# A change to a kernel

A Trainium2 kernel in raw Bass. Each change is traced through the code before it is run; then its result is given, and at the end why.

## The inputs

From the reference program:

~~~python
kernel_name = 'mk_xattn_ffn_d1_seqx_r2_26bdc1'
~~~

The reference program's inputs, by name, type and shape:

~~~text
x: float32 [8, 224, 512]
ctx_1024: float32 [8, 750, 512]
L0_xattn_wq: float32 [512, 512]
L0_xattn_bq: float32 [512]
L0_xattn_wk: float32 [512, 512]
L0_xattn_bk: float32 [512]
L0_xattn_wv: float32 [512, 512]
L0_xattn_bv: float32 [512]
L0_xattn_wo: float32 [512, 512]
L0_xattn_bo: float32 [512]
L0_ffn_w_gate: float32 [1408, 512]
L0_ffn_w_up: float32 [1408, 512]
L0_ffn_w_down: float32 [512, 1408]
~~~

## The kernel

This version passes the check below. Parts that the changes do not touch are left out, as marked.

~~~python
from contextlib import ExitStack
import concourse.bass as bass
from concourse import mybir
F32 = mybir.dt.float32
F32R = mybir.dt.float32r
ALU = mybir.AluOpType
ACT = mybir.ActivationFunctionType
AX = mybir.AxisListType
P = 128
B, SQ, D = 8, 224, 512
SK = 750
H = 16
DK = D // H
KC = D // P
HG = P // DK
G = H // HG
UNITS = B * G
QT = SQ // 2
KH = 376
K_HALVES = ((0, KH), (KH, SK - KH))
CH = 125
NCH = SK // CH
# ... lines 23 to 25 left out
NT = B * SQ // P
SLICES = ((0, 512), (512, 512), (1024, 384))
W_ITEMS = 3 * FC
W_BATCH = (W_ITEMS - 1) // B
W_GROUPS = [(2 * (c0 // P) + part * (width // P), 2 * (c0 // P) + (part + 1) * (width // P))
# ... lines 31 to 36 left out
SCORE_SCALE = float(DK) ** -0.5
# ... lines 38 to 40 left out
def wait(eng, sem, value):
    if not isinstance(value, int) or value > 0:
        eng.wait_ge(sem, value)
# ... lines 44 to 47 left out
        first, last = n == 0, n == len(parts) - 1
# ... lines 49 to 52 left out
class Quantiser:
# ... lines 54 to 67 left out
    def scales(self, dve, n, slot, src, width, again=False):
        nb = width // BLK
        s = self.scale[:, slot, 0:nb]
        wait(dve, self.value_ready, n if again else n - 1)
        self.nc.vector.tensor_reduce(self.bmax[:, slot, 0:nb], by_block(src), axis=AX.X, op=ALU.max,
                                     apply_absolute_value=True).then_inc(self.bmax_ready, 1)
        wait(dve, self.bmax_ready, n + 1)
        self.nc.vector.tensor_scalar(s, self.bmax[:, slot, 0:nb], 1.0 / 6.0, TINY, ALU.mult, ALU.max
                                     ).then_inc(self.scale_ready, 1)
        wait(dve, self.scale_ready, n + 1)
        self.nc.vector.reciprocal(self.inv[:, slot, 0:nb], s).then_inc(self.inv_ready, 1)
        wait(dve, self.inv_ready, n + 1)
        self.nc.vector.tensor_scalar(self.ninv[:, slot, 0:nb], self.inv[:, slot, 0:nb], -DOWN, None,
                                     ALU.mult).then_inc(self.ninv_ready, 1)
    def ratios(self, pool, n, slot, src, width):
        wait(pool, self.ninv_ready, n + 1)
        wait(pool, self.value_ready, n)
        self.nc.gpsimd.tensor_tensor(by_block(self.code[:, 0:width]), by_block(src),
                                     self.wide(self.ninv, slot, width // BLK), ALU.mult
                                     ).then_inc(self.ratio_ready, 1)
    def magnitudes(self, act, n, width):
        wait(act, self.ratio_ready, n + 1)
        self.nc.scalar.activation(self.mag[:, 0:width], self.code[:, 0:width], ACT.Abs, scale=STEP
                                  ).then_inc(self.mag_ready, 1)
    def codes(self, dve, n, width):
        code, mag = self.code[:, 0:width], self.mag[:, 0:width]
        wait(dve, self.mag_ready, n + 1)
        self.nc.vector.scalar_tensor_tensor(out=code, in0=mag, scalar=FLOOR, in1=code, op0=ALU.max,
                                            op1=ALU.add).then_inc(self.sum_ready, 1)
        wait(dve, self.sum_ready, n + 1)
        self.nc.vector.scalar_tensor_tensor(out=code, in0=mag, scalar=FLOOR, in1=code, op0=ALU.max,
                                            op1=ALU.subtract).then_inc(self.code_ready, 1)
    def values(self, pool, n, slot, dst, width):
        wait(pool, self.code_ready, n + 1)
        self.nc.gpsimd.tensor_tensor(by_block(dst), by_block(self.code[:, 0:width]),
                                     self.wide(self.scale, slot, width // BLK), ALU.mult
                                     ).then_inc(self.value_ready, 1)
def make_identity(pool, identity, ready):
    pool.memset(identity[:, :], 0.0).then_inc(ready, 1)
    pool.wait_ge(ready, 1)
    pool.affine_select(out=identity[:, :], in_=identity[:, :], compare_op=ALU.not_equal, fill=1.0,
                       base=0, pattern=[[-1, P]], channel_multiplier=1).then_inc(ready, 1)
def prepare(nc, x, wqT, bq, wkT, wvT, w_items, wk_hi, wk_lo, wv_hi, wv_lo, q_s, w_s, kstack, qstack,
            ctxT, ctx_raw):
    with ExitStack() as ctx:
# ... lines 113 to 120 left out
        xt, xn = sb("xt", [QT, X_SLOTS, 2, D]), sb("xn", [QT, 2, 2, D])
        st, mv = sb("st", [QT, 2, 6]), sb("mv", [QT, 2, 2])
        std, rstd = sb("std", [QT, 2]), sb("rstd", [QT, 2])
        xT_hi, xT_lo = sb("xT_hi", [P, 2, KC, SQ], F32R), sb("xT_lo", [P, 2, KC, SQ], F32R)
        qst_hi, qst_lo = sb("qst_hi", [P, 2, G, SQ], F32R), sb("qst_lo", [P, 2, G, SQ], F32R)
        identity = sb("identity0", [P, P])
# ... lines 127 to 147 left out
        def _(sp):
            xv = x.rearrange("(b t p) d -> b p t d", t=2, p=QT)
            def load_x(b):
                wait(sp, xn_ready, 2 * (b - X_SLOTS + 1))
# ... lines 152 to 163 left out
            for b in range(B):
                if b + X_SLOTS < B:
# ... lines 166 to 174 left out
            for k in range(2):
                sp.wait_ge(q_stored[k], 16 * B)
        @block.gpsimd
        def _(pool):
            make_identity(pool, identity, identity_ready)
# ... lines 180 to 189 left out
        def _(act):
# ... lines 191 to 193 left out
            def x_hi(b):
                for t in range(2):
                    act.wait_ge(xT_done, 2 * b + t + 1)
                    nc.scalar.activation(xT_hi[:, b % 2, :, t * QT:(t + 1) * QT],
                                         t_banks[t][:, 0:KC * QT].rearrange("p (c q) -> p c q", c=KC),
                                         ACT.Copy).then_inc(xT_hi_ready, 1)
            def weight_hi(k, hi):
                act.wait_ge(w_loaded[k], 16)
                nc.scalar.activation(hi[:, :, :], wraw[:, k], ACT.Copy).then_inc(w_hi_ready, 1)
            norm(0)
            for c in range(KC):
                act.wait_ge(wq_loaded[c], 16)
                nc.scalar.activation(wq_hi[:, c], wraw[:, 0, c], ACT.Copy).then_inc(wq_hi_ready, 1)
# ... lines 207 to 209 left out
            for b in range(B):
                if b + 2 < B:
                    norm(b + 2)
                if b + 1 < B:
                    x_hi(b + 1)
                for g in range(G):
                    act.wait_ge(q_done, G * b + g + 1)
                    if g == 0:
                        wait(act, q_stored[b % 2], 32 * (b // 2))
                    nc.scalar.activation(qst_hi[:, b % 2, g, :], q_banks[g][:, 0:SQ], ACT.Identity,
# ... lines 220 to 225 left out
            nc.scalar.activation(w_T[:, :, :], w_bank[:, :].rearrange("p (c q) -> p c q", c=KC), ACT.Copy
                                 ).then_inc(item_copied, 1)
        @block.vector
        def _(dve):
            def norm(b):
                s = b % X_SLOTS
                dve.wait_ge(x_loaded[s], 16 * (b // X_SLOTS + 1))
                wait(dve, xn_ready, 2 * b)
# ... lines 234 to 242 left out
                nc.vector.reciprocal(rstd[:, :], std[:, :]).then_inc(rstd_ready, 1)
                dve.wait_ge(rstd_ready, b + 1)
                wait(dve, xT_done, 2 * (b - 1))
                for t in range(2):
                    nc.vector.tensor_scalar(xn[:, b % 2, t, :], xt[:, s, t, :], mv[:, t, 0:1],
                                            rstd[:, t:t + 1], ALU.subtract, ALU.mult
                                            ).then_inc(xn_ready, 1)
            def x_lo(b):
                for t in range(2):
                    dve.wait_ge(xT_hi_ready, 2 * b + t + 1)
                    s = slice(t * QT, (t + 1) * QT)
                    nc.vector.tensor_tensor(
                        xT_lo[:, b % 2, :, s],
                        t_banks[t][:, 0:KC * QT].rearrange("p (c q) -> p c q", c=KC),
# ... lines 257 to 268 left out
            for b in range(B):
                if b + 2 < B:
                    norm(b + 2)
                if b + 1 < B:
                    x_lo(b + 1)
                for g in range(G):
                    dve.wait_ge(q_hi_ready, G * b + g + 1)
                    nc.vector.scalar_tensor_tensor(
                        out=qst_lo[:, b % 2, g, :], in0=q_banks[g][:, 0:SQ], scalar=bq_sb[:, g:g + 1],
# ... lines 278 to 287 left out
        def _(pe):
            def turn_x(b):
                for t in range(2):
                    pe.wait_ge(xn_ready, 2 * b + t + 1)
                    wait(pe, xT_lo_ready, 2 * b + t - 1)
                    for c in range(KC):
                        last = nc.tensor.transpose(t_banks[t][:, c * QT:(c + 1) * QT],
                                                   xn[:, b % 2, t, c * P:(c + 1) * P],
                                                   identity[0:QT, 0:QT])
# ... lines 297 to 299 left out
            for b in range(B):
                if 1 < b + 1 < B:
# ... lines 302 to 305 left out
                for g in range(G):
                    wait(pe, q_lo_ready, G * (b - 1) + g + 1)
                    split_products(nc, q_banks[g][:, 0:SQ], [
# ... lines 309 to 313 left out
            pe.wait_ge(quant.value_ready, 1)
            for c in range(KC):
                last = nc.tensor.transpose(w_bank[:, c * P:(c + 1) * P], wt[:, c * P:(c + 1) * P],
                                           identity[:, :])
            last.then_inc(item_T, 1)
EARLY = 3
NORM_AT = (3, 4, 4, 4)
def has_early(g, last):
    return not last or g + 2 < G
def unit_plan(g, last):
    pieces = {0: [("K", 0), ("V", 0), ("K", 1), ("V", 1), ("V", 2), ("V", 3), ("V", 4), ("V", 5)],
              1: [("K", 0), ("K", 1), ("T", 0), ("T", 1)],
              2: [("K", 0), ("K", 1), ("T", 2), ("T", 3)],
              3: [("K", 0), ("K", 1)]}[g]
    if last and g > 0:
        pieces = [p for p in pieces if p[0] != "K"]
    next_unit = not (last and g == G - 1)
    fills = [("fill", n, kind, k, quarter) for n, (kind, k) in enumerate(pieces)
             for quarter in range(1 if kind == "T" else KC)]
    maxima = [("max", h, t) for h in range(HG) for t in range(2)][EARLY:] if next_unit else []
    main = []
    for h in range(HG):
        for c in range(NCH // 2):
            if c < 2 - h % 2:
                main += maxima[:1]
                maxima = maxima[1:]
            main.append(("scores", h, c))
            if (h, c) == (HG - 1, 1) and next_unit:
# ... lines 342 to 348 stand in the diff
        plan.append(op)
        if op[0] in ("max", "scores"):
            plan += fills[slot * len(fills) // slots:(slot + 1) * len(fills) // slots]
            slot += 1
    return plan + main[end:], pieces
def attend(nc, ctxT, bk, q_s, w_items, w_s, att_s, wk_hi, wk_lo, wv_hi, wv_lo, kstack, qstack,
           ctx_raw, woT, early_w, wo_raw, wo_loaded, ffw_loaded):
    with ExitStack() as ctx:
        def sb(name, shape, dt=F32):
            return ctx.enter_context(nc.sbuf_tensor(name, shape, dt))
        def sem(name):
            return ctx.enter_context(nc.semaphore(name))
        ctx_hi, ctx_lo = sb("ctx_hi", [P, KC, SK], F32R), sb("ctx_lo", [P, KC, SK], F32R)
        kT_hi, kT_lo = sb("kT_hi", [P, 2, SK], F32R), sb("kT_lo", [P, 2, SK], F32R)
        bk_sb = sb("bk_sb", [P, G])
        v_sb = sb("v_sb", [CH, NCH, D])
        probs = sb("probs", [CH, HG, NCH * SQ])
        half_sum = sb("half_sum", [CH, HG, 3 * SQ])
        ones = sb("ones", [CH, DK])
        identity = sb("identity1", [P, P])
        mx, neg = sb("mx", [QT, 2 * HG]), sb("neg", [QT, 4 * HG])
        neg_hi = sb("neg_hi", [QT, 2 * HG], F32R)
        mrow = sb("mrow", [4 * HG, QT], F32R)
        rsum = sb("rsum", [P, SQ])
        att = sb("att", [P, 2, SQ])
        wt = sb("wt1", [P, W_BATCH, 512])
        w_T = sb("w_T1", [P, 2, KC, P])
        quant = Quantiser(nc, sb, sem, "w", 512, 2)
# ... lines 377 to 382 stand in the diff
        ctx_loaded, ctx_hi_ready = sem("ctx_loaded"), sem("ctx_hi_ready")
        ctx_lo_even, ctx_lo_odd = sem("ctx_lo_even"), sem("ctx_lo_odd")
        piece_done, k_hi_ready, k_split, v_ready = (sem("piece_done"), sem("k_hi_ready"),
                                                    sem("k_split"), sem("v_ready"))
        k_stacked = [sem(f"k_stacked{i}") for i in range(G)]
        first_k_stacked = [sem(f"first_k_stacked{j}") for j in range(HG)]
        q_stacked = [sem(f"q_stacked{i}") for i in range(G)]
        m_stacked = [sem(f"m_stacked{i}") for i in range(G)]
        tile_done, max_ready = sem("tile_done"), sem("max_ready")
        neg_hi_ready, neg_copied, neg_ready = sem("neg_hi_ready"), sem("neg_copied"), sem("neg_ready")
        mT_done, mrow_ready = sem("mT_done"), sem("mrow_ready")
        scores_done, probs_ready, sums_ready = sem("scores_done"), sem("probs_ready"), sem("sums_ready")
        pv_done, rsum_ready, att_ready = sem("pv_done"), sem("rsum_ready"), sem("att_ready")
        att_stored = [sem("att_stored0"), sem("att_stored1")]
        items_loaded, wT_ready = sem("items_loaded"), sem("wT_ready")
        wT_stored = [sem("wT_stored0"), sem("wT_stored1")]
        K_DMAS, Q_DMAS, M_DMAS = 3 * HG, 3, 2
# ... lines 400 to 405 stand in the diff
            before = sum(len(plans[i, last][1]) for i in range(g))
            a_batch = sum(len(plans[i, False][1]) for i in range(G))
            return b * a_batch + (FIRST_PIECES + before + n)
        def batches(fori, batch):
            batch(0, False)
            with fori(1, B - 1) as b:
                batch(b, False)
            batch(B - 1, True)
        block = ctx.enter_context(nc.Block())
        @block.sync
        def _(sp):
            ctx_v = ctxT.rearrange("b (c p) s -> b p c s", p=P)
            sp.dma_start(bk_sb[:, :], bk).then_inc(bk_loaded, 16)
            def load_q(b, g):
                for r, hl in enumerate((0, 1, 0)):
                    src = q_s[hl, bass.ds(b, 1), g * P:(g + 1) * P, :].rearrange(
                        "b (j i) q -> i (b j) q", i=DK)
                    sp.dma_start(qstack[r * DK:(r + 1) * DK, g, :, :].bitcast(F32), src
                                 ).then_inc(q_stacked[g], 16)
            def stack_k(g, by_head=None):
                for j in range(HG):
                    for r, part in enumerate((kT_hi, kT_hi, kT_lo)):
                        sp.dma_start(kstack[r * DK:(r + 1) * DK, g, j, :].bitcast(F32),
                                     part[j * DK:(j + 1) * DK, g % 2, :].bitcast(F32)
                                     ).then_inc(by_head[j] if by_head else k_stacked[g], 16)
            def stack_m(g):
                for r in range(2):
                    dst = qstack[96 + r:97 + r, g, :, :].rearrange("o h (t q) -> o (h t) q", t=2)
                    sp.dma_start(dst.bitcast(F32), mrow[2 * HG * r:2 * HG * (r + 1), :].bitcast(F32)
                                 ).then_inc(m_stacked[g], 16)
            def load_items(b):
                sp.dma_start(wt[:, :, :], w_items[bass.ds(b * W_BATCH + 1, W_BATCH)].rearrange(
                    "n p c -> p n c")).then_inc(items_loaded, 16)
            def load_early(g):
                if g == 0:
                    sp.wait_ge(ctx_lo_even, 2 * B)
                    sp.wait_ge(ctx_lo_odd, 2 * B)
                    sp.dma_start(wo_raw, woT.rearrange("(c p) n -> p c n", p=P)
                                 ).then_inc(wo_loaded, 16)
                    sp.wait_ge(k_split, 2 * UNITS)
                    sp.wait_ge(v_ready, NCH * B)
                else:
                    for k in (2 * g - 2, 2 * g - 1) if g < G - 1 else ():
                        first, end = W_GROUPS[k]
                        sp.dma_start(early_w[:, first:end].bitcast(F32),
                                     w_s[first:end].rearrange("n p c q -> p n c q")
                                     ).then_inc(ffw_loaded[k], 16)
            def store_att(bb, g, ready):
                sp.wait_ge(att_ready, ready)
                sp.dma_start(att_s[g * P:(g + 1) * P, bass.ds(bb, SQ)], att[:, g % 2, :]
                             ).then_inc(att_stored[g % 2], 16)
            load_items(0)
            for V in range(AHEAD):
                load_q(0, V)
            for V in range(AHEAD):
                if V == AHEAD - 1:
                    sp.wait_ge(mrow_ready, 1)
                    stack_m(0)
                sp.wait_ge(k_split, 2 * V + 2)
                stack_k(V, first_k_stacked if V == 0 else None)
            def batch(b, last):
                snap = (lambda v: v) if isinstance(b, int) else sp.snap
                next_b = snap(b + 1)
                items_used = snap(b * W_BATCH + W_BATCH)
                v = [{"scores": snap(b * (12 * G) + 12 * g), "att": snap(b * G + g),
                      "k": snap(b * (2 * G) + (2 * (g + AHEAD) + 2)), "m": snap(b * G + (g + 2)),
                      "wT": [snap(b * W_BATCH + k + 1) for k in (2 * g - 2, 2 * g - 1)]}
# ... lines 473 to 479 left out
                for g in range(G):
                    with_k = ("K", 0) in plans[g, last][1]
                    bb, gg = (b, g + AHEAD) if g == 0 else (next_b, g - 1)
                    if with_k:
                        wait(sp, scores_done, v[g]["scores"])
                        load_q(bb, gg)
                    if g > 0:
                        store_att(b * SQ, g - 1, v[g]["att"])
                    elif not isinstance(b, int) or b > 0:
                        store_att((b - 1) * SQ, G - 1, v[g]["att"])
                    for n, k in enumerate(k for kind, k in plans[g, last][1] if kind == "T"):
                        sp.wait_ge(wT_ready, v[g]["wT"][n])
                        sp.dma_start(w_s[bass.ds(b * W_BATCH + (k + 1), 1)].rearrange("n p c q -> p (n c) q"),
                                     w_T[:, k % 2]).then_inc(wT_stored[k % 2], 16)
                    if g == 2 and not last:
                        sp.wait_ge(wT_ready, items_used)
                        load_items(next_b)
                    if not (last and g == G - 1):
                        sp.wait_ge(mrow_ready, v[g]["m"])
                        stack_m((g + 1) % G)
                    if with_k:
                        sp.wait_ge(k_split, v[g]["k"])
# ... lines 502 to 505 left out
            store_att((B - 1) * SQ, G - 1, UNITS)
            for k in range(2):
                sp.wait_ge(att_stored[k], 16 * UNITS // 2)
                sp.wait_ge(wT_stored[k], 16 * B * W_BATCH // 2)
        @block.gpsimd
        def _(pool):
            pool.memset(ones[:, :], 1.0).then_inc(ones_ready, 1)
            pool.wait_ge(ones_ready, 1)
            make_identity(pool, identity, const_ready)
# ... lines 515 to 520 left out
            def half_sums(b, g, h):
                pool.wait_ge(probs_ready, b * 48 + (12 * g + 3 * h + 3))
                nc.gpsimd.tensor_tensor(half_sum[:, h, :], probs[:, h, 0:3 * SQ],
                                        probs[:, h, 3 * SQ:6 * SQ], ALU.add).then_inc(sums_ready, 1)
            pool.wait_ge(const_ready, 2)
            split_ctx(0)
            def batch(b, last):
                for g in range(G):
                    for h in range(HG):
                        k = h - 1 if g == 0 else W_BATCH - 1
                        if k >= 0 and (g == 0 or g == 1 and h == 0):
                            quant.values(pool, b * W_BATCH + k, k % 2, wt[:, k, :], 512)
                        if g == 0:
                            quant.ratios(pool, b * W_BATCH + h, h % 2, wt[:, h, :], 512)
                        if h == 0:
                            wait(pool, pv_done, b * G + g)
                        half_sums(b, g, h)
                    if g == 0 and not last:
                        split_ctx(b + 1)
            batches(pool.Fori, batch)
        @block.scalar
        def _(act):
            def split_ctx(b):
                wait(act, ctx_loaded, b * 16)
                for c in range(KC):
                    nc.scalar.activation(ctx_hi[:, c, :], ctx_raw[:, c, :], ACT.Copy
                                         ).then_inc(ctx_hi_ready, 1)
            def k_hi(g, bank, hh):
                k0, keys = K_HALVES[hh]
                nc.scalar.activation(kT_hi[:, g % 2, k0:k0 + keys], side_banks[bank][:, 0:keys], ACT.Identity,
# ... lines 551 to 557 stand in the diff
            for V in range(AHEAD):
                if V >= 2:
                    for j in range(HG):
                        act.wait_ge(first_k_stacked[j], 16 * K_DMAS // HG)
                for hh in range(2):
                    act.wait_ge(piece_done, 2 * V + hh + 1)
                    k_hi(V, hh, hh)
            row_of_maxima(0)
            def batch(b, last):
                for g in range(G):
                    plan, pieces = plans[g, last]
                    for op, *at in plan:
                        if op == "scores":
                            h, cp = at
                            if cp == 0:
                                wait(act, sums_ready, b * 16 + (4 * (g - 1) + h + 1))
                            act.wait_ge(scores_done, b * 48 + (12 * g + 3 * h + cp + 1))
                            nc.scalar.activation(probs[:, h, 2 * cp * SQ:2 * (cp + 1) * SQ],
                                                 score_banks[(3 * h + cp) % 2][0:CH, 0:2 * SQ],
                                                 ACT.Exp, scale=SCORE_SCALE).then_inc(probs_ready, 1)
                        elif op == "fill":
                            n, kind, k, quarter = at
                            if kind == "T" or quarter < KC - 1:
                                continue
                            act.wait_ge(piece_done, piece_number(b, g, n, last) + 1)
                            if kind == "K":
# ... lines 584 to 592 stand in the diff
                        elif op == "turn":
                            act.wait_ge(m_stacked[g], b * (16 * M_DMAS) + 16 * M_DMAS)
                            row_of_maxima(b * G + (g + 1))
                    if g == 0 and not last:
                        act.wait_ge(piece_done, piece_number(b, 1, 0, last))
                        split_ctx(b + 1)
            batches(act.Fori, batch)
        @block.vector
        def _(dve):
            def split_ctx(b):
                for c in (1, 3):
                    dve.wait_ge(ctx_hi_ready, b * KC + (c + 1))
                    nc.vector.tensor_tensor(ctx_lo[:, c, :], ctx_raw[:, c, :],
                                            ctx_hi[:, c, :].bitcast(F32), ALU.subtract
                                            ).then_inc(ctx_lo_odd, 1)
            def maximum(V, h, t):
                if h == 0 and t == 0:
                    wait(dve, neg_ready, V)
                dve.wait_ge(tile_done, V * (2 * HG) + (2 * h + t + 1))
                nc.vector.reduce_max(mx[:, 2 * h + t:2 * h + t + 1], max_banks[0:QT, t, :, 0:KH],
                                     AX.XY).then_inc(max_ready, 1)
            def early_maxima(V):
                for n in range(EARLY):
                    maximum(V, *divmod(n, 2))
            def negate(V):
                dve.wait_ge(max_ready, V * (2 * HG) + 2 * HG)
                wait(dve, mT_done, V)
                nc.vector.tensor_scalar(neg_hi[:, :], mx[:, :], -1.0, None, ALU.mult
                                        ).then_inc(neg_hi_ready, 1)
                dve.wait_ge(neg_hi_ready, V + 1)
                nc.vector.tensor_copy(neg[:, 0:2 * HG], neg_hi[:, :].bitcast(F32)
                                      ).then_inc(neg_copied, 1)
                dve.wait_ge(neg_copied, V + 1)
                nc.vector.scalar_tensor_tensor(out=neg[:, 2 * HG:4 * HG], in0=mx[:, :], scalar=-1.0,
                                               in1=neg_hi[:, :].bitcast(F32), op0=ALU.mult,
                                               op1=ALU.subtract).then_inc(neg_ready, 1)
            def k_lo(g, bank, hh, count):
                dve.wait_ge(k_hi_ready, count)
                k0, keys = K_HALVES[hh]
                nc.vector.scalar_tensor_tensor(out=kT_lo[:, g % 2, k0:k0 + keys],
                                               in0=side_banks[bank][:, 0:keys],
# ... lines 634 to 646 stand in the diff
            for V in range(AHEAD - 1):
                for hh in range(2):
                    k_lo(V, hh, hh, 2 * V + hh + 1)
            V = AHEAD - 1
            for h in range(HG):
                for t in range(2):
                    maximum(0, h, t)
                if h % 2:
                    k_lo(V, h // 2, h // 2, 2 * V + h // 2 + 1)
            negate(0)
            early_maxima(1)
            def batch(b, last):
# ... lines 659 to 671 stand in the diff
                                negate(b * G + (g + 1))
# ... lines 673 to 685 stand in the diff
                            k = h - 1 if g == 0 else W_BATCH - 1
                            if k >= 0 and (g == 0 or g == 1 and h == 0):
                                quant.codes(dve, b * W_BATCH + k, 512)
                            if g == 0:
                                if h == 0:
                                    dve.wait_ge(items_loaded, b * 16 + 16)
                                quant.scales(dve, b * W_BATCH + h, h % 2, wt[:, h, :], 512)
                    if has_early(g, last):
                        early_maxima(b * G + (g + 2))
# ... lines 695 to 701 stand in the diff
                wait(pe, max_ready, V * (2 * HG) + (2 * h + t - 1))
                for s, k0 in enumerate((0, SK - KH)):
                    last = nc.tensor.matmul(max_banks[0:QT, t, s, 0:KH],
                                            qstack[0:96, g, h, t * QT:(t + 1) * QT],
                                            kstack[0:96, g, h, k0:k0 + KH], start=True, stop=True)
                last.then_inc(tile_done, 1)
            def early_max_scores(V, g, k_count, q_count, n):
                if n == 0:
                    pe.wait_ge(k_stacked[g], k_count)
                    pe.wait_ge(q_stacked[g], q_count)
                if n < EARLY:
                    max_scores(V, g, *divmod(n, 2))
            def scores(b, g, h, cp):
                wait(pe, probs_ready, b * 48 + (12 * g + 3 * h + cp - 1))
                for k in range(2):
                    c = 2 * cp + k
                    last = nc.tensor.matmul(score_banks[(3 * h + cp) % 2][0:CH, k * SQ:(k + 1) * SQ],
                                            kstack[:, g, h, c * CH:(c + 1) * CH], qstack[:, g, h, :],
                                            start=True, stop=True)
                last.then_inc(scores_done, 1)
            def context_ready(b, c):
                pe.wait_ge((ctx_lo_even, ctx_lo_odd)[c % 2], b * 2 + (c // 2 + 1))
            def project_k(g, bank, hh, c):
                k0, keys = K_HALVES[hh]
                return split_products(nc, side_banks[bank][:, 0:keys], [
                    (wk_hi[:, c, g * P:(g + 1) * P], wk_lo[:, c, g * P:(g + 1) * P],
                     ctx_hi[:, c, k0:k0 + keys], ctx_lo[:, c, k0:k0 + keys])],
                    start=c == 0, stop=c == KC - 1)
            def project_v(n, bank, c):
                s = slice(n * CH, (n + 1) * CH)
                return split_products(nc, side_banks[bank][0:CH, :], [
                    (ctx_hi[:, c, s], ctx_lo[:, c, s], wv_hi[:, c, :], wv_lo[:, c, :])],
# ... lines 734 to 740 stand in the diff
                if c == 0:
                    wait(pe, k_split, 2 * V + hh - 1)
                if V == 0 and hh == 0:
                    context_ready(0, c)
                mm = project_k(V, hh, hh, c)
                if c == KC - 1:
                    mm.then_inc(piece_done, 1)
            for V in range(AHEAD - 1):
                for hh in range(2):
                    for c in range(KC):
                        first_keys(V, hh, c)
            pe.wait_ge(q_stacked[0], 16 * Q_DMAS)
            for h in range(HG):
                pe.wait_ge(first_k_stacked[h], 16 * K_DMAS // HG)
# ... lines 755 to 768 stand in the diff
                        elif op == "scores":
                            h, cp = at
                            if h == 0 and cp == 0:
                                pe.wait_ge(m_stacked[g], b * (16 * M_DMAS) + 16 * M_DMAS)
# ... lines 773 to 779 stand in the diff
                                if k == 0 and g == 1:
                                    context_ready(b + 1, quarter)
                                last_mm = project_k((g + AHEAD) % G, bank, k, quarter)
                                left[bank] = (k_split, b * 8 + (2 * (g + AHEAD) + k + 1))
                            elif kind == "V":
                                last_mm = project_v(k, bank, quarter)
                                left[bank] = (v_ready, b * NCH + (k + 1))
                            else:
                                pe.wait_ge(quant.value_ready, b * W_BATCH + (k + 1))
                                for c in range(KC):
                                    last_mm = nc.tensor.transpose(
                                        side_banks[bank][:, c * P:(c + 1) * P],
                                        wt[:, k, c * P:(c + 1) * P], identity[:, :])
                                left[bank] = (wT_ready, b * W_BATCH + (k + 1))
# ... lines 794 to 802 stand in the diff
                        if c == 0:
                            pe.wait_ge(probs_ready, b * 48 + (12 * g + 11))
                        elif c == NCH - 2:
                            pe.wait_ge(probs_ready, b * 48 + (12 * g + 12))
                        if has_early(g, last):
                            nb, ng = divmod(g + 2, G)
# ... lines 809 to 822 stand in the diff
            batches(pe.Fori, batch)
def feed_forward(nc, x, bo, bv, att_s, w_s, x2_s, out, early_w, raw_buf, wo_raw, wo_loaded, w_loaded):
    with ExitStack() as ctx:
        def sb(name, shape, dt=F32):
            return ctx.enter_context(nc.sbuf_tensor(name, shape, dt))
        def sem(name):
            return ctx.enter_context(nc.semaphore(name))
        w_hi = sb("w_hi", [P, W_ITEMS, KC, P], F32R)
        late_lo = sb("late_lo", [P, W_ITEMS - EARLY_ITEMS, KC, P], F32R)
        wo_hi, wo_lo = sb("wo_hi", [P, KC, D], F32R), sb("wo_lo", [P, KC, D], F32R)
        bv_sb, bo_sb = sb("bv_sb", [P, KC]), sb("bo_sb", [P, D])
        xb = sb("xb", [P, D])
        att_hi, att_lo = sb("att_hi", [P, KC, P], F32R), sb("att_lo", [P, KC, P], F32R)
        x2, x2r, y = sb("x2", [P, D]), sb("x2r", [P, D]), sb("y", [P, D])
        hbuf = raw_buf[:, 0:2 * FF].rearrange("p (a n) -> p a n", a=2)
        sil = sb("sil", [P, 2, 512])
        yT_hi, yT_lo = sb("yT_hi", [P, KC, P], F32R), sb("yT_lo", [P, KC, P], F32R)
        hT_hi, hT_lo = sb("hT_hi", [P, FC, P], F32R), sb("hT_lo", [P, FC, P], F32R)
        st, mv, std, rstd = sb("st2", [P, 6]), sb("mv2", [P, 2]), sb("std2", [P, 1]), sb("rstd2", [P, 1])
        identity = sb("identity2", [P, P])
        quant = Quantiser(nc, sb, sem, "h", FF, 2)
        gu_banks = ctx.enter_context(nc.psum_tensor("gu_banks", [P, 2, 2, 512], F32))
        o_bank = ctx.enter_context(nc.psum_tensor("o_bank", [P, 512], F32))
        t_banks = [ctx.enter_context(nc.psum_tensor(f"t_bank{i}", [P, 512], F32)) for i in range(2)]
        d_bank = ctx.enter_context(nc.psum_tensor("d_bank", [P, 512], F32))
        identity_ready = sem("identity_ready2")
        bv_loaded, bo_loaded = sem("bv_loaded"), sem("bo_loaded")
        wo_hi_ready, wo_lo_ready = sem("wo_hi_ready"), sem("wo_lo_ready")
        w_hi_ready, w_lo_ready = sem("ffw_hi_ready"), sem("ffw_lo_ready")
# ... lines 852 to 861 left out
        def lo_items(first, end):
            if end <= EARLY_ITEMS:
                return early_w[:, first:end]
            return late_lo[:, first - EARLY_ITEMS:end - EARLY_ITEMS]
# ... lines 866 to 897 left out
        def _(sp):
            def load_weights(k):
                first, end = W_GROUPS[k]
                sp.dma_start(lo_items(first, end).bitcast(F32),
                             w_s[first:end].rearrange("n p c q -> p n c q")
# ... lines 903 to 912 left out
            def step(i, par):
# ... lines 914 to 928 left out
                if has_d(i):
                    sp.wait_ge(x2_stored, x2_rows_stored)
                    wait(sp, out_stored, out_bytes)
# ... lines 932 to 941 left out
        def _(pool):
            make_identity(pool, identity, identity_ready)
# ... lines 944 to 960 left out
        def _(act):
            act.wait_ge(wo_loaded, 16)
            for c in range(KC):
                nc.scalar.activation(wo_hi[:, c, :], wo_raw[:, c, :], ACT.Copy).then_inc(wo_hi_ready, 1)
# ... lines 965 to 970 left out
            def hi_of(group, bank, dst):
                act.wait_ge(T_done, group + 1)
                n = dst.shape[1]
                nc.scalar.activation(dst, t_banks[bank][:, 0:n * P].rearrange("p (c q) -> p c q", c=n),
                                     ACT.Copy).then_inc(T_hi_ready, 1)
# ... lines 976 to 978 left out
            def silu(i, n):
                width = SLICES[n][1]
                act.wait_ge(gate_done, i * 3 + (n + 4))
                wait(act, h_ready, i * 3 + (n + 2))
                nc.scalar.activation(sil[:, n % 2, 0:width], gu_banks[:, n % 2, 0, 0:width], ACT.Silu
                                     ).then_inc(sil_ready, 1)
            def weights_hi(groups):
                for k in groups:
                    act.wait_ge(w_loaded[k], 16)
                    first, end = W_GROUPS[k]
                    nc.scalar.activation(w_hi[:, first:end], lo_items(first, end).bitcast(F32),
                                         ACT.Copy).then_inc(w_hi_ready, 1)
# ... lines 991 to 1027 left out
        def _(dve):
# ... lines 1029 to 1040 left out
            def residual(i):
                dve.wait_ge(o_done, i + 3)
                dve.wait_ge(xb_ready, i + 3)
                wait(dve, x2_stored, i * 16 + 32)
# ... lines 1045 to 1052 left out
                nc.vector.reciprocal(rstd[:, :], std[:, :]).then_inc(rstd_ready, 1)
                dve.wait_ge(rstd_ready, i + 3)
                nc.vector.tensor_scalar(y[:, :], x2[:, :], mv[:, 0:1], rstd[:, :], ALU.subtract,
                                        ALU.mult).then_inc(y_ready, 1)
            def gated(i, par, n):
# ... lines 1058 to 1060 left out
                nc.vector.tensor_tensor(hbuf[:, 1 - par, c0:c0 + width], sil[:, n % 2, 0:width],
                                        gu_banks[:, n % 2, 1, 0:width], ALU.mult
                                        ).then_inc(h_ready, 1)
            def lo_of(group, bank, hi, lo):
                dve.wait_ge(T_hi_ready, group + 1)
                n = lo.shape[1]
                nc.vector.tensor_tensor(lo, t_banks[bank][:, 0:n * P].rearrange("p (c q) -> p c q", c=n),
# ... lines 1068 to 1077 left out
            def weights_lo(groups):
                for k in groups:
                    dve.wait_ge(w_hi_ready, k + 1)
                    first, end = W_GROUPS[k]
                    lo = lo_items(first, end)
                    nc.vector.tensor_tensor(lo, lo.bitcast(F32), w_hi[:, first:end].bitcast(F32),
# ... lines 1084 to 1129 left out
        def _(pe):
# ... lines 1131 to 1135 left out
            def turn(group, bank, item, src, width):
                pe.wait_ge(quant.value_ready, item + 1)
                wait(pe, T_lo_ready, group - 1)
                for c in range(width // P):
                    last = nc.tensor.transpose(t_banks[bank][:, c * P:(c + 1) * P],
                                               src[:, c * P:(c + 1) * P], identity[:, :])
                last.then_inc(T_done, 1)
            def turn_h(i, par, n):
                c0, width = SLICES[n]
                turn(h_group(i, n), h_bank(i, n), h_item(i), hbuf[:, par, c0:c0 + width], width)
            def gate_up(i, n):
                c0, width = SLICES[n]
                wait(pe, h_ready, i * 3 + (n + 2))
                for part, done in ((0, gate_done), (1, up_done)):
                    if number(i) and i == -1:
                        pe.wait_ge(w_lo_ready, 2 * n + part + 1)
                    first, end = W_GROUPS[2 * n + part]
                    hi, lo = w_hi[:, first:end], lo_items(first, end)
# ... lines 1154 to 1157 left out
            def step(i, par):
                if has_o(i):
                    wait(pe, x2_ready, i + 2)
# ... lines 1161 to 1179 left out
                if has_o(i):
                    turn(y_group(i), y_bank(i), y_item(i), y[:, :], D)
                if has_d(i):
                    wait(pe, out_ready, i)
# ... lines 1184 to 1193 left out
def bass_cross_attention_ffn(nc, x, ctxT, wqT, bq, wkT, bk, wvT, bv, woT, bo, w_items, out):
    with ExitStack() as ctx:
        q_s = nc.dram_tensor("q_s", [2, B, D, SQ], F32, kind="Internal").ap()
        att_s = nc.dram_tensor("att_s", [D, B * SQ], F32, kind="Internal").ap()
        w_s = nc.dram_tensor("w_s", [W_ITEMS, P, KC, P], F32, kind="Internal").ap()
        x2_s = nc.dram_tensor("x2_s", [B * SQ, D], F32, kind="Internal").ap()
# ... lines 1200 to 1207 left out
        with ExitStack() as kept:
            kstack = kept.enter_context(nc.sbuf_tensor("kstack", [P, G, HG, SK], F32R))
            qstack = kept.enter_context(nc.sbuf_tensor("qstack", [P, G, HG, SQ], F32R))
# ... lines 1211 to 1216 left out
def kernel(**inputs):
# ... lines 1218 to 1227 left out
    laid = {
        "x": given["x"].reshape(B * SQ, D),
# ... lines 1230 to 1240 left out
    args.append(nc.dram_tensor("out", (B * SQ, D), F32, kind="ExternalOutput").ap())
    bass_cross_attention_ffn(nc, *args)
    got = run_bass_kernel_spmd(nc, [arrays], core_ids=[0])
    return got.results[0]["out"].reshape(B, SQ, D)
~~~

## The check

Each version is built for the chip and then run in the instruction-level simulator with its race detector on. The run must end, and the outputs must be finite and agree with the reference within bounds. A version can fail by a data race, a semaphore race, a deadlock, NaN or inf, wrong values, a read of memory that it has not written, or a refusal by the build. The simulator fills memory that was never written with NaN and refuses most reads of bytes that still belong to an earlier tile.

## Change 1, to the kernel above

~~~diff
--- before.py
+++ after.py
@@ -342,7 +342,7 @@
                 main.append(("turn",))
         main.append(("head", h))
     assert not maxima
-    end = main.index(("turn",)) if next_unit else len(main)
+    end = len(main)
     slots = sum(op[0] in ("max", "scores") for op in main[:end])
     plan, slot = [], 0
     for op in main[:end]:
@@ -377,6 +377,7 @@
         max_banks = ctx.enter_context(nc.psum_tensor("max_banks", [P, 2, 2, 512], F32))
         score_banks = [ctx.enter_context(nc.psum_tensor(f"score_bank{i}", [P, 512], F32))
                        for i in range(2)]
+        max_turned = max_banks[0:4 * HG, 0, 0, KH:KH + QT]
         side_banks = [ctx.enter_context(nc.psum_tensor(f"side_bank{i}", [P, 512], F32))
                       for i in range(2)]
         const_ready, ones_ready, bk_loaded = sem("const_ready"), sem("ones_ready"), sem("bk_loaded")
@@ -400,6 +401,11 @@
         AHEAD = 3
         FIRST_PIECES = 2 * AHEAD
         plans = {(g, last): unit_plan(g, last) for g in range(G) for last in (False, True)}
+        def side(g, n, last):
+            before = sum(len(plans[i, last][1]) + 1 for i in range(g))
+            return (before + n) % 2
+        def products_bank(g, last):
+            return side(g, len(plans[g, last][1]), last)
         def k_count(b, g):
             return b * (16 * K_DMAS) + (16 * K_DMAS if g else 0)
         def piece_number(b, g, n, last):
@@ -551,7 +557,7 @@
                                      bias=bk_sb[:, g:g + 1]).then_inc(k_hi_ready, 1)
             def row_of_maxima(V):
                 act.wait_ge(mT_done, V + 1)
-                nc.scalar.activation(mrow[:, :], side_banks[0][0:4 * HG, 0:QT], ACT.Copy
+                nc.scalar.activation(mrow[:, :], max_turned, ACT.Copy
                                      ).then_inc(mrow_ready, 1)
             split_ctx(0)
             act.wait_ge(bk_loaded, 16)
@@ -584,9 +590,9 @@
                                 if k == 0:
                                     pb, pg = divmod(g + AHEAD - 2, G)
                                     act.wait_ge(k_stacked[pg], k_count(b + pb, pg))
-                                k_hi((g + AHEAD) % G, n % 2, k)
+                                k_hi((g + AHEAD) % G, side(g, n, last), k)
                             else:
-                                nc.scalar.activation(v_sb[:, k, :], side_banks[n % 2][0:CH, :], ACT.Copy
+                                nc.scalar.activation(v_sb[:, k, :], side_banks[side(g, n, last)][0:CH, :], ACT.Copy
                                                      ).then_inc(v_ready, 1)
                         elif op == "head" and g == 0:
                             quant.magnitudes(act, b * W_BATCH + at[0], 512)
@@ -634,13 +640,13 @@
                                                scalar=bk_sb[:, g:g + 1],
                                                in1=kT_hi[:, g % 2, k0:k0 + keys].bitcast(F32),
                                                op0=ALU.add, op1=ALU.subtract).then_inc(k_split, 1)
-            def normalise(before, g, b_stored):
+            def normalise(before, g, b_stored, bank):
                 dve.wait_ge(pv_done, before + 1)
                 wait(dve, att_ready, before)
-                nc.vector.reciprocal(rsum[:, :], side_banks[1][:, SQ:2 * SQ]).then_inc(rsum_ready, 1)
+                nc.vector.reciprocal(rsum[:, :], side_banks[bank][:, SQ:2 * SQ]).then_inc(rsum_ready, 1)
                 dve.wait_ge(rsum_ready, before + 1)
                 wait(dve, att_stored[g % 2], b_stored * 32 + 16 * (g // 2))
-                nc.vector.tensor_tensor(att[:, g % 2, :], side_banks[1][:, 0:SQ], rsum[:, :], ALU.mult
+                nc.vector.tensor_tensor(att[:, g % 2, :], side_banks[bank][:, 0:SQ], rsum[:, :], ALU.mult
                                         ).then_inc(att_ready, 1)
             split_ctx(0)
             dve.wait_ge(bk_loaded, 16)
@@ -659,13 +665,13 @@
                 for g in range(G):
                     plan, pieces = plans[g, last]
                     if last and g == G - 1:
-                        normalise(b * G + (g - 1), g - 1, b)
+                        normalise(b * G + (g - 1), g - 1, b, products_bank(g - 1, last))
                     for op, *at in plan:
                         if op == "max" and 2 * at[0] + at[1] == NORM_AT[g]:
                             if g > 0:
-                                normalise(b * G + (g - 1), g - 1, b)
+                                normalise(b * G + (g - 1), g - 1, b, products_bank(g - 1, last))
                             elif not isinstance(b, int) or b > 0:
-                                normalise(b * G - 1, G - 1, b - 1)
+                                normalise(b * G - 1, G - 1, b - 1, products_bank(G - 1, False))
                         if op == "max":
                             maximum(b * G + (g + 1), *at)
                             if at == [HG - 1, 1]:
@@ -673,13 +679,13 @@
                         elif op == "fill":
                             n, kind, k, quarter = at
                             if kind == "K" and quarter == KC - 1:
-                                k_lo((g + AHEAD) % G, n % 2, k, b * 8 + (2 * (g + AHEAD) + k + 1))
+                                k_lo((g + AHEAD) % G, side(g, n, last), k, b * 8 + (2 * (g + AHEAD) + k + 1))
                             elif kind == "T":
                                 dve.wait_ge(piece_done, piece_number(b, g, n, last) + 1)
                                 wait(dve, wT_stored[k % 2], b * 32 + 16 * (k // 2))
                                 nc.vector.tensor_copy(
                                     w_T[:, k % 2],
-                                    side_banks[n % 2][:, :].rearrange("p (c q) -> p c q", c=KC)
+                                    side_banks[side(g, n, last)][:, :].rearrange("p (c q) -> p c q", c=KC)
                                 ).then_inc(wT_ready, 1)
                         elif op == "head":
                             h = at[0]
@@ -695,7 +701,7 @@
                     if g == 0 and not last:
                         split_ctx(b + 1)
             batches(dve.Fori, batch)
-            normalise(UNITS - 1, G - 1, B - 1)
+            normalise(UNITS - 1, G - 1, B - 1, products_bank(G - 1, True))
         @block.tensor
         def _(pe):
             def max_scores(V, g, h, t):
@@ -734,7 +740,8 @@
                     start=c == 0, stop=c == KC - 1)
             def turn_maxima(V):
                 pe.wait_ge(neg_ready, V + 1)
-                nc.tensor.transpose(side_banks[0][0:4 * HG, 0:QT], neg[:, :], identity[0:QT, 0:QT]
+                wait(pe, mrow_ready, V)
+                nc.tensor.transpose(max_turned, neg[:, :], identity[0:QT, 0:QT]
                                     ).then_inc(mT_done, 1)
             pe.wait_ge(const_ready, 2)
             def first_keys(V, hh, c):
@@ -755,14 +762,18 @@
                 for t in range(2):
                     max_scores(0, 0, h, t)
                     first_keys(AHEAD - 1, h // 2, 2 * (h % 2) + t)
-            pe.wait_ge(k_split, FIRST_PIECES - 1)
             turn_maxima(0)
             for n in range(EARLY):
                 early_max_scores(1, 1, k_count(0, 1), 16 * Q_DMAS, n)
             def batch(b, last):
                 for g in range(G):
                     plan, pieces = plans[g, last]
-                    left = [(mrow_ready, b * G + (g + 1)), (att_ready, b * G + g)]
+                    left = [None, None]
+                    before = side(g, -1, last)
+                    left[before] = (att_ready, b * G + g)
+                    left[1 - before] = ((k_split, b * 8 + 2 * AHEAD), (v_ready, b * NCH + NCH),
+                                        (wT_ready, b * W_BATCH + 2),
+                                        (wT_ready, b * W_BATCH + 4))[g]
                     for op, *at in plan:
                         if op == "max":
                             max_scores(b * G + (g + 1), (g + 1) % G, *at)
@@ -773,7 +784,7 @@
                             scores(b, g, h, cp)
                         elif op == "fill":
                             n, kind, k, quarter = at
-                            bank = n % 2
+                            bank = side(g, n, last)
                             if quarter == 0:
                                 wait(pe, *left[bank])
                             if kind == "K":
@@ -794,9 +805,9 @@
                             if kind == "T" or quarter == KC - 1:
                                 last_mm.then_inc(piece_done, 1)
                         elif op == "turn":
-                            wait(pe, *left[0])
                             turn_maxima(b * G + (g + 1))
-                    wait(pe, *left[1])
+                    bank = products_bank(g, last)
+                    wait(pe, *left[bank])
                     if g == 0:
                         pe.wait_ge(v_ready, b * NCH + NCH)
                     for c in range(NCH):
@@ -809,14 +820,14 @@
                             early_max_scores(b * G + (g + 2), ng, k_count(b + nb, ng),
                                              (b + nb) * (16 * Q_DMAS) + 16 * Q_DMAS, c)
                         for h in range(HG):
-                            nc.tensor.matmul(side_banks[1][h * DK:(h + 1) * DK, 0:SQ],
+                            nc.tensor.matmul(side_banks[bank][h * DK:(h + 1) * DK, 0:SQ],
                                              v_sb[:, c, g * P + h * DK:g * P + (h + 1) * DK],
                                              probs[:, h, c * SQ:(c + 1) * SQ],
                                              start=(c == 0), stop=(c == NCH - 1))
                     pe.wait_ge(sums_ready, b * 16 + (4 * g + 4))
                     for c in range(3):
                         for h in range(HG):
-                            last_mm = nc.tensor.matmul(side_banks[1][h * DK:(h + 1) * DK, SQ:2 * SQ],
+                            last_mm = nc.tensor.matmul(side_banks[bank][h * DK:(h + 1) * DK, SQ:2 * SQ],
                                                        ones[:, :], half_sum[:, h, c * SQ:(c + 1) * SQ],
                                                        start=(c == 0), stop=(c == 2))
                     last_mm.then_inc(pv_done, 1)
~~~

### Trace

1. The hunks in order.
- `unit_plan`: `end = len(main)`, so fills are spread over every max/scores slot, past the turn.
- New `max_turned = max_banks[0:4 * HG, 0, 0, KH:KH + QT]`: 16 partitions, columns 376 to 488 of the bank at (t=0, s=0).
- New `side` and `products_bank`: alternating numbering of the side banks over pieces plus one products group per unit.
- ACT: `row_of_maxima` reads `max_turned`; `k_hi` and the V copy take `side(...)`.
- DVE: `normalise` takes a bank; `k_lo` and the T copy take `side(...)`; the final call gets `products_bank(G - 1, True)`.
- PE: `turn_maxima` waits `mrow_ready` at V and writes `max_turned`; the prologue `k_split` wait and the `left[0]` wait before the turn go; `left` is rebuilt; products and row sums go to `side_banks[bank]`.

2. Shapes. `neg` is [112, 16], so its transpose is [16, 112]. 376 + 112 = 488, within 512 fp32 of one bank. Each `max_banks[:, t, s, :]` is 2 KiB, one bank. The max matmuls write columns 0:376 and `reduce_max` reads 0:KH, so no byte is shared. The transpose may clear the bank's written bits, but every max matmul is `start=True, stop=True`, with nothing accumulating across it. The operand is legal and values are not disturbed by the bits.

3. Side-bank numbering, non-last batches. Pieces are 8, 4, 4, 2; with one added each, 9, 5, 5, 3, total 22, which is even, so every batch starts at parity 0. g=0: pieces 0,1,...,1, products 8 -> 0. g=1 starts at 9: 1,0,1,0, products 13 -> 1. g=2 starts at 14: 0,1,0,1, products 18 -> 0. g=3 starts at 19: 1,0, products 21 -> 1. In the next batch `side(0, -1)` is 1, which matches.

4. The last batch has 8, 2, 2, 0 pieces. g=1: 1,0, products 11 -> 1. g=2 starts at 12: 0,1, products 14 -> 0. g=3 starts at 15: no pieces, products 1. `products_bank(G - 1, True)` gives 1, the bank written. Batch 0 of DVE skips its first normalise; later ones use `products_bank(G - 1, False)` = 1. These agree with PE.

5. Do the `left` entries name the last reader of each bank? g=0: the bank opposite the products is 0, last filled by K1 of the previous g=3, with final count (b-1)*8 + 2*6 + 2 = b*8 + 6 = `b * 8 + 2 * AHEAD`. In batch 0 that is 6, covering both prologue halves; piece 0 takes it on bank 0, before piece 1 touches bank 1 with `att_ready` 0. g=1: V5 sat on bank 1, `v_ready` b*6+6. g=2: T1 on bank 0, `wT_ready` +2. g=3: T3, +4. In the last batch T1 is on 0 and T3 on 1, and g=3 products take bank 1 with the +4 wait. The counts fit, so side banks are not overwritten early.

6. Could the new `att_ready` waits deadlock against DVE order? In last g=1 there are 2 fills over 5 + 12 = 17 slots: T0 lands at slot 8, T1 at slot 16. Max 4, where normalise runs, is among the first slots. DVE therefore normalises before it waits for T1's `piece_done`. In non-last g=1 there are 10 fills, and piece 1's first quarter is fill 4, near slot 8, also later. For g=0, piece 1 begins at fill 4, slot 2, and normalise is at the first max. No cycle appears here.

7. Is the turn write safe against earlier readers? `turn_maxima(V)` waits `neg_ready` V+1, after all eight maxima of V have been read by DVE, and `mrow_ready` V, after ACT's previous read. No later max scores have been issued yet. That side is ordered.

8. Is ACT's read of `max_turned` ordered with the next PE write to the same bank? Prologue: PE issues `turn_maxima(0)`, then `early_max_scores(1, 1, k_count(0, 1), 16 * Q_DMAS, n)`. At n=0 it waits `k_stacked[1]` at 16*K_DMAS and `q_stacked[1]`, then `max_scores(1, 1, 0, 0)` waits `max_ready` at 8 - 1 = 7. `neg_ready` 1 already followed `max_ready` 8. The sync queue runs `load_q` for all three units first and `stack_k(1)` before `sp.wait_ge(mrow_ready, 1)` at V = 2, so neither DMA semaphore implies `mrow_ready` 1. Thus PE may write `max_banks[0:112, 0, 0, 0:376]` while ACT, released by `mT_done` 1, runs `nc.scalar.activation(mrow[:, :], max_turned, ...)`. Both touch quadrant 0 of one bank.

9. Do disjoint columns excuse this? The Trainium skill's PSUM page says two engines on one bank and 32-partition quadrant at once collide even at disjoint columns, and the hardware does not stall. ACT reads partitions 0 to 15, and PE writes 0 to 111, including that quadrant.

10. Does a steady-state wait close it? In unit g the turn follows scores (3, 1). ACT runs the exp of (3, 1), count 12g+11, then `row_of_maxima`, then the exp of (3, 2), count 12g+12. At c = 0 PE waits only `b * 48 + (12 * g + 11)`, which precedes the mrow read, and then issues early score n=0, with t=0. The 12g+12 wait comes at c = NCH - 2 = 4. The K for unit g+2 was stacked in the previous unit, behind the earlier mrow count only. `left[bank]` names `wT_ready`, `att_ready` and the like, none downstream of this mrow read. `m_stacked` is waited at the next unit's first scores, which is too late.

11. DVE adds a second overlap. `early_maxima` reads bank (0, 0) after `tile_done`, which again does not include `mrow_ready`; ACT and DVE reads of one bank and quadrant can coincide. Before the change the turn used side bank 0, whose next fill was held by `left[0] = (mrow_ready, b * G + (g + 1))`. That ordering has no counterpart for the max bank; the new `mrow_ready` wait guards only the following turn.

12. Weighing. Side-bank rotation, shapes and progress hold. The fault met first is the unordered PSUM bank pair in the prologue, directly after `turn_maxima(0)`, and it recurs each unit that has early scores. Values would be unaffected in a purely byte-level view, which leaves some chance of a pass if only overlapping bytes were compared; the stated check includes bank conflicts. The forecast is a data race, PE against ACT on max bank (0, 0).

Verdict before the run: it fails with a data race (chance of passing: 17 in 100).

### Result

The version failed with a data race.

~~~text
PsumBankConflict: PSUM bank conflict (core 0): PE WRITE(max_banks) and the earlier Activation READ(max_banks) both use PSUM bank 0, partitions 0-31, and nothing orders them: the earlier instruction is Activation instruction #75 and engine PE is only synchronized with Activation instructions through #74.
Prior Instruction I-1746 : ACT Activation wait:S[mT_done]>=1 out=[dt.float32r@mrow_set:[[112, 16], [1, 112]]] in=[dt.float32@max_banks_set+376:[[2048, 16], [1, 112]], 0, 1, 0] func=ActivationFunctionType.Copy  update:S[mrow_ready]++1
Current Instruction I-3279 :  PE Matmult wait:S[max_ready]>=7 out=[dt.float32@max_banks_set:[[2048, 112], [1, 376]]] in=[dt.float32r@kstack_set+3000:[[12000, 96], [1, 376]], dt.float32r@qstack_set+896:[[3584, 96], [1, 112]]] start_tensor_calc=True stop_tensor_calc=True tile_size=(128, 128) tile_position=(0, 0) 
~~~

## Trying a fix

Step 8 of the trace found this. Activation #75 is `row_of_maxima(0)`, released by `mT_done` 1. The PE matmul at `max_ready` 7 is `max_scores(1, 1, 0, 0)`. PE knows ACT only through #74, so `mrow_ready` 1 must be waited before that first early write, and likewise in each unit.

~~~diff
--- before.py
+++ after.py
@@ -714,4 +714,5 @@
             def early_max_scores(V, g, k_count, q_count, n):
                 if n == 0:
+                    wait(pe, mrow_ready, V)
                     pe.wait_ge(k_stacked[g], k_count)
                     pe.wait_ge(q_stacked[g], q_count)
~~~

Early scores of unit V follow `turn_maxima(V - 1)`, whose ACT read raises `mrow_ready` to V, so PE writes after it. DVE inherits the order through `tile_done`. Every unit after the first starts with early scores. ACT reaches that copy needing only PE work issued before the products, so no cycle is expected. What remains is a fault hidden behind the first, perhaps in the rotated side banks, whose counts agree when recounted. Chance of passing: 88 in 100.

The patched version passed the check.

The run confirms that no unordered access is left to report; it was not run on a chip. The patch cures the fault: PE waits for the `mrow` copy before the next bank write. It gives up overlap between that copy and early score n=0. The cause's "likewise in each unit" is false: at g=0 `v_ready` already ordered the pair, and g=2 and g=3 of the last batch have no early scores.

## Why change 1 failed

The deciding rule is in the Trainium skill's PSUM page and in the message: two engines conflict on one bank and 32-partition quadrant when nothing orders them, even at disjoint columns.

Before the change, the transpose used side bank 0, whose next fill waited on `left[0]`, `(mrow_ready, b * G + (g + 1))`.

On a chip (not run), the page says such overlap raises `PSUM_COLLISION` and can return wrong data, so it is harmful when the accesses coincide.

The trace in hindsight. Step 8 decided it, and step 9's disjoint-column rule is confirmed.

Step 12 is false in "it recurs each unit that has early scores". At g=0, `pe.wait_ge(v_ready, b * NCH + NCH)` precedes them, a wait that step 10 leaves out. Fills 30 and 31 of 32, the end of V5, fall at slot 16, after `turn`, so ACT's V5 copy follows its `mrow` copy and orders the pair. It recurs at g=1, 2 and 3 where early scores exist. Step 12 says "the stated check includes bank conflicts": the check as stated names a data race and no bank conflict, and it is the run that shows a bank conflict counted as one.

Step 11's DVE overlap, likewise absent at g=0, is not in the patched version: PE waits for `mrow_ready` before the early scores, and DVE reads them only after `tile_done`. Neither recurrence nor DVE overlap was reported.

To carry over. When a result is moved into spare columns of another PSUM bank, check that the next access to that bank and quadrant by any other engine is ordered after the reader of the moved result, directly or through another wait; a wait that guards only the next write of the moved result does not do this.
